# A change to a kernel

A Trainium2 kernel in raw Bass. Each change is traced through the code before it is run; then its result is given, and at the end why.

## The inputs

The reference program's inputs, by name, type and shape:

~~~text
x: float32 [32, 100, 256]
ctx_1024: float32 [32, 361, 256]
L0_xattn_Wq: float32 [256, 256]
L0_xattn_bq: float32 [256]
L0_xattn_Wk: float32 [256, 256]
L0_xattn_bk: float32 [256]
L0_xattn_Wv: float32 [256, 256]
L0_xattn_bv: float32 [256]
L0_xattn_gamma: float32 [256]
L0_xattn_beta: float32 [256]
L0_ffn_ln_g: float32 [256]
L0_ffn_ln_b: float32 [256]
L0_ffn_rW: float32 [256, 8]
L0_ffn_rb: float32 [8]
L0_ffn_W1: float32 [8, 256, 512]
L0_ffn_b1: float32 [8, 512]
L0_ffn_W2: float32 [8, 512, 256]
L0_ffn_b2: float32 [8, 256]
~~~

## The kernel

This version passes the check below. Parts that the changes do not touch are left out, as marked.

~~~python
import concourse.bass as bass
from concourse import mybir
from contextlib import ExitStack
FP32 = mybir.dt.float32
BF16 = mybir.dt.bfloat16
I32 = mybir.dt.int32
U32 = mybir.dt.uint32
ALU = mybir.AluOpType
ACT = mybir.ActivationFunctionType
AXIS = mybir.AxisListType
B, Q, D = 32, 100, 256
KEYS = 361
H, DH = 16, 16
E, HF = 8, 512
EPS = 1e-5
KT = 3
KPAD = KT * 128
LAST = KEYS - 2 * 128
# ... lines 19 to 22 left out
G = 4
# ... lines 24 to 32 left out
NT = (2 * B * Q + E * 127) // 128
ROW = D + 2
CH = 16
EARLY = 24
GROUPS = [slice(0, EARLY), slice(EARLY, B)]
class Batch:
    def __init__(self, turn, c):
        self.index = turn * 3 + c if c or isinstance(turn, int) else turn * 3
        self.slot = c % 3
        self.turn = turn + c // 3 if c // 3 else turn
        self.known = isinstance(turn, int)
    def valid(self):
        return not self.known or 0 <= self.index < B
class Tile:
    def __init__(self, turn, c):
        self.known = isinstance(turn, int)
        self.base, self.c = turn, c
        self.index = turn * 4 + c if c or self.known else turn * 4
        self.slot = c % 2
        self.ring = c % 4
        self.pair = turn * 2 + c // 2 if c // 2 or self.known else turn * 2
        self.turn = turn + c // 4 if c // 4 else turn
    def later(self, n):
        return Tile(self.base, self.c + n)
def after(eng, sem, value):
    if isinstance(value, int) and value <= 0:
        return
    eng.wait_ge(sem, value)
# ... lines 61 to 80 left out
    before = [o for o in others if o[0] < at(name, here)]
# ... lines 82 to 93 left out
def build(nc, x, ctx_t, wq_t, bq, wk_t, bk, wv_t, bv, gamma, beta, ln_g, ln_b, rw, rb, w1, b1, w2, b2,
          ident_d, route_c, sum_c, zscr, zf_d, odd_d, out):
    es = ExitStack()
    with es:
        def sem(name):
            return es.enter_context(nc.semaphore(name))
        def sb(stack, name, shape, dt=FP32):
            return stack.enter_context(nc.sbuf_tensor(name, shape, dt))
        def pb(stack, name, shape, dt=FP32):
            return stack.enter_context(nc.psum_tensor(name, shape, dt))
# ... lines 104 to 108 left out
        lnb_c = sb(es, "lnb_c", [128, 2])
        b1_s = sb(es, "b1_s", [128, E, 4])
        route_const, rw_scaled, shift_done, rb_shifted, b1_loaded, b1_shift, b1_shifted = (sem(k) for k in (
            "route_const", "rw_scaled", "shift_done", "rb_shifted", "b1_loaded", "b1_shift", "b1_shifted"))
        rb_s = sb(es, "rb_s", [Q, E])
        w1_s = sb(es, "w1_s", [128, 2, E, HF])
        ident = sb(es, "ident", [128, 128])
        mean0 = sb(es, "mean0", [Q, B])
        rstd0 = sb(es, "rstd0", [Q, B])
# ... lines 118 to 121 left out
        w1_loaded = sem("w1_loaded")
# ... lines 123 to 128 left out
        wt = sb(es, "wt", [Q, 2, B])
        ct = sb(es, "ct", [128, 3, 2, KPAD])
        k_part = sb(es, "k_part", [128, 3, 3, 2, KPAD], BF16)
# ... lines 132 to 138 stand in the diff
        def carve(flat, sizes):
            at, parts = 0, []
            for n in sizes:
# ... lines 142 to 161 left out
        route_step, exp_ready, picks_ready, sums_done = (sem(k) for k in ("route_step", "exp_ready", "picks_ready", "sums_done"))
# ... lines 163 to 174 left out
        def route_exponentials(act, group):
            part = GROUPS[group]
            act.wait_ge(exp_asked, group + 1)
            nc.scalar.activation(pr[:, part], big1[:, part], ACT.Exp).then_inc(exp_ready, 1)
# ... lines 179 to 199 left out
        def gates(dve, group):
# ... lines 201 to 206 left out
        def store_gates(sp, group):
            part = GROUPS[group]
            sp.wait_ge(gates_ready, 2 * group + 2)
            sp.dma_start(zf_d[part, :, D:ROW].rearrange("b q c -> q b c"), wq2[:, part]).then_inc(gates_stored, 16)
# ... lines 211 to 233 left out
        att = ExitStack()
        with att:
# ... lines 236 to 239 left out
            wv_s = sb(att, "wv_s", [128, 2, D])
            bq_s = sb(att, "bq_s", [128, 2])
            bk_s = sb(att, "bk_s", [128, 2])
            bv_s = sb(att, "bv_s", [128, D])
            row_c = [sb(att, f"row_c{k}", [Q, D]) for k in range(2)]
            drow = sb(att, "drow", [Q, D])
# ... lines 246 to 249 left out
            q_stack = sb(att, "q_stack", [128, 3, H, QPAD], BF16)
            v_neg = sb(att, "v_neg", [128, KT * H, DH])
            v_aug = sb(att, "v_aug", [128, 3, KT * H, 32])
            negmax = sb(att, "negmax", [Q, 3, H])
            m_rows = sb(att, "m_rows", [Q, 3 * H], BF16)
            m_rest = sb(att, "m_rest", [Q, H])
            m_part = sb(att, "m_part", [3 * H, Q], BF16)
            ident_bf = sb(att, "ident_bf", [Q, Q], BF16)
            zt_s = sb(att, "zt_s", [128, G * Q])
# ... lines 259 to 265 stand in the diff
            nmean = sb(att, "nmean", [Q, 1])
            nb = sb(att, "nb", [Q, 1])
            nb2 = sb(att, "nb2", [Q, 2])
            nb0 = sb(att, "nb0", [Q, B])
            td = sb(att, "td", [Q, D])
# ... lines 271 to 275 left out
            rstd2 = sb(att, "rstd2", [Q, 2])
            gain = sb(att, "gain", [Q, 1])
# ... lines 278 to 284 stand in the diff
            pj = [pb(att, f"pj{k}", [128, 512]) for k in range(2)]
            zt = pb(att, "zt", [128, 512])
            tr = pb(att, "tr", [128, 512])
# ... lines 288 to 291 left out
            z_loaded = [sem(f"z_loaded{k}") for k in range(3)]
# ... lines 293 to 299 left out
            s_row_done, max_done = sem("s_row_done"), sem("max_done")
            m_split, mt_done, m_copied = sem("m_split"), sem("mt_done"), sem("m_copied")
            s_t_done, exp_done, p_ready, pv_done = sem("s_t_done"), sem("exp_done"), sem("p_ready"), sem("pv_done")
            zt_copied, zrow_done, z_step = sem("zt_copied"), sem("zrow_done"), sem("z_step")
            zf_stored = [sem(f"zf_stored{k}") for k in range(3)]
            var_ready, var2_ready, rstd_ready, rstd2_ready = sem("var_ready"), sem("var2_ready"), sem("rstd_ready"), sem("rstd2_ready")
            u_ready, nb_ready, nb2_ready, gain_ready = sem("u_ready"), sem("nb_ready"), sem("nb2_ready"), sem("gain_ready")
            y_normalised, y_step, zf_ready = sem("y_normalised"), sem("y_step"), sem("zf_ready")
            stats_done, aggregated = sem("stats_done"), sem("aggregated")
            rstd0_ready, nb0_ready, td_ready, xbeta_ready = sem("rstd0_ready"), sem("nb0_ready"), sem("td_ready"), sem("xbeta_ready")
            zft_done, zft_copied, logits_done, logits_ready = sem("zft_done"), sem("zft_copied"), sem("logits_done"), sem("logits_ready")
# ... lines 311 to 320 left out
            def _(sp):
# ... lines 322 to 327 left out
                sp.dma_start(bv_s[:], bv.unsqueeze(0).broadcast_to([128, D])).then_inc(v_const, 16)
# ... lines 329 to 333 left out
                sp.dma_start(q_stack[ROWS:128].rearrange("r s h k -> r (s h k)").rearrange("r (a n) -> r a n", n=8 * QPAD),
                             pad_rows[:].unsqueeze(1).broadcast_to([128 - ROWS, 3 * H // 8, 8 * QPAD])).then_inc(stacks_padded, 16)
                sp.dma_start(ct[:, 2, :, 0:KEYS], ctx_t[2]).then_inc(ctx_loaded[2], 16)
                sp.wait_ge(pad_written, 3)
                def later_loads():
                    pad_keys(slice(1, 3), others_padded)
                    for dst, src in zip(row_c, (gamma, beta)):
                        sp.dma_start(dst[:], src.unsqueeze(0).broadcast_to([Q, D])).then_inc(tail_const, 16)
                def iteration(turn, i):
                    if isinstance(turn, int) and i == -1:
                        later_loads()
                    for s in range(NG):
                        early = moment(turn, i, s)
                        for n in due(turn, i, s, 4, "SP", "ctx"):
                            if n.known and n.index < 3:
                                continue
                            sp.wait_ge(v2_done, n.index - 2)
                            sp.wait_ge(v01_done, n.index - 2)
# ... lines 352 to 359 stand in the diff
                        for d in due(turn, i, s, -1, "SP", "zout"):
                            sp.wait_ge(z_step, Z_STEPS * d.index + Z_STEPS)
                            sp.dma_start(zscr[d.slot].rearrange("h q w -> q h w"), zn[:]).then_inc(z_stored[d.slot], 16)
                        for w in due(turn, i, s, 3, "SP", "q"):
                            sp.wait_ge(q_low_ready, w.index + 1)
                            after(sp, s_t_done, NG * w.index - NG * 2)
# ... lines 366 to 368 left out
                        for w in due(turn, i, s, 3, "SP", "k"):
                            sp.wait_ge(k_low_ready, w.index + 1)
                            after(sp, s_t_done, NG * w.index - NG * 2)
                            for g, p in enumerate(PROD):
                                sp.dma_start(k_stack[g:ROWS:len(PROD), w.slot].rearrange("r h k -> r (h k)"),
# ... lines 374 to 380 stand in the diff
                            store_gates(sp, 0)
                    if isinstance(turn, int) and i == 30:
# ... lines 383 to 388 stand in the diff
            @blk.gpsimd
            def _(pool):
# ... lines 391 to 393 left out
                for n, (dst, fill) in enumerate(((half[:], -0.5), (unit[:], 1.0), (v_aug[:, :, :, DH:32], 0.0), (v_aug[:, :, :, DH:DH + 1], 1.0))):
# ... lines 395 to 397 left out
                def inverse_deviation_x(k):
                    pool.wait_ge(ln0_step, 8 * (k + 1))
                    g.tensor_tensor(rstd0[:, X_PARTS[k]], ln0[0][:, X_PARTS[k]], half[:, 0:1].broadcast_to([Q, X_PARTS[k].stop - X_PARTS[k].start]), ALU.pow).then_inc(rstd0_ready, 1)
                inverse_deviation_x(0)
                def iteration(turn, i):
# ... lines 403 to 406 left out
                    for s in range(NG):
# ... lines 408 to 425 left out
                        for e in due(turn, i, s, -2, "POOL", "rstd2"):
                            pool.wait_ge(var2_ready, 3 * e.index + 3)
                            g.tensor_tensor(rstd2[:], var2[:], half[:], ALU.pow).then_inc(rstd2_ready, 1)
                            pool.wait_ge(rstd2_ready, e.index + 1)
                            g.tensor_tensor(nb2[:], nmean[:].broadcast_to([Q, 2]), rstd2[:], ALU.mult).then_inc(nb2_ready, 1)
                            g.tensor_tensor(gain[:], rstd2[:, 0:1], unit[:], ALU.add).then_inc(gain_ready, 1)
# ... lines 432 to 441 left out
                            g.tensor_tensor(q_rest[:], q_rest[:], q_part[:, a.slot, 0, :, 0:Q], ALU.subtract).then_inc(q_rest_ready, 1)
                        for e in due(turn, i, s, -2, "POOL", "u"):
# ... lines 444 to 450 stand in the diff
                            pool.wait_ge(rstd_ready, e.index + 1)
                            g.tensor_tensor(nb[:], nmean[:], rstd[:], ALU.mult).then_inc(nb_ready, 1)
# ... lines 453 to 456 left out
            def _(pe):
# ... lines 458 to 482 left out
                def project_keys(a, t):
# ... lines 484 to 488 left out
                    for c in range(2):
                        last = nc.tensor.matmul(pj[1][:, 0:KEYS], wk_s[:, c, t * 128:t * 128 + 128],
                                                ct[:, a.slot, c, 0:KEYS], start=(c == 0), stop=(c == 1))
                    last.then_inc(k_done, 1)
                def transpose_rows(a):
# ... lines 494 to 497 left out
                    for c in range(2):
                        last = nc.tensor.transpose(pj[0][:, c * Q:c * Q + Q], drow[:, c * 128:c * 128 + 128], ident[0:Q, 0:Q])
                    last.then_inc(dt_done, 1)
                def project_queries(a):
                    pe.wait_ge(dt_copied, a.index + 1)
                    wait_bank_free(pj_low, "q", a)
                    for t in range(2):
                        for c in range(2):
                            last = nc.tensor.matmul(pj[0][:, t * Q:t * Q + Q], wq_s[:, c, t * 128:t * 128 + 128],
                                                    dt_s[:, c, :], start=(c == 0), stop=(c == 1))
                    last.then_inc(q_done, 1)
                def project_values(b, kt):
# ... lines 510 to 516 left out
                    for c in range(2):
                        last = nc.tensor.matmul(bank[:, kt % 2 * D:kt % 2 * D + D], ct[:, b.slot, c, kt * 128:kt * 128 + 128],
                                                wv_s[:, c, :], start=(c == 0), stop=(c == 1))
                    if kt > 0:
                        last.then_inc((v01_done, v2_done)[kt - 1], 1)
                def score_rows(b, h):
# ... lines 523 to 527 left out
                    if h == 0 and b.known and b.index == 1:
                        pe.wait_ge(others_padded, 16)
                    after(pe, max_done, H * b.index + h - 1)
                    nc.tensor.matmul(s_row[h % 2][:, 0:KEYS], q_stack[0:MROW, b.slot, h, :],
                                     k_stack[0:MROW, b.slot, h, 0:KEYS], start=True, stop=True).then_inc(s_row_done, 1)
                def max_transposed(b):
                    pe.wait_ge(m_split, M_STEPS * (b.index + 1))
                    if b.known and b.index == 0:
                        pe.wait_ge(ident_ready, 1)
                    wait_bank_free(tr_users, "max", b)
                    nc.tensor.matmul(tr[0:3 * H, 0:Q], m_rows[:], ident_bf[:], start=True, stop=True).then_inc(mt_done, 1)
                def scores(b, g):
                    if g == 0:
                        pe.wait_ge(m_stacked[b.slot], 16 * b.turn + 16)
                    after(pe, exp_done, NG * b.index + g - 1)
                    kt = g % KT
                    for j in range(4):
                        h = 4 * (g // KT) + j
# ... lines 546 to 562 stand in the diff
                    for grp in range(G):
                        last = nc.tensor.transpose(tr[0:Q, grp * 128:grp * 128 + 128], zt_s[:, grp * Q:grp * Q + Q], ident[:])
                    last.then_inc(zrow_done, 1)
                def zf_transposed(f):
# ... lines 567 to 573 stand in the diff
                        pe.wait_ge(rw_scaled, 2)
                    pe.wait_ge(zft_copied, f.index + 1)
                    wait_bank_free(tr_users, "router", f)
                    for c in range(2):
                        last = nc.tensor.matmul(tr[0:Q, 256:256 + E], zft[:, c * Q:c * Q + Q], rw_s[:, c, :], start=(c == 0), stop=(c == 1))
                    last.then_inc(logits_done, 1)
                pe.wait_ge(memsets, 4)
                def iteration(turn, i):
# ... lines 582 to 589 stand in the diff
                        n, g = lagging(turn, i, s, SCORES_LAG)
                        if n.valid():
                            scores(n, g)
                        for kt in range(3):
                            for b in due(turn, i, s, 1, "PE", f"v{kt}"):
                                project_values(b, kt)
# ... lines 596 to 599 left out
                        b = Batch(turn, i + 1)
                        for h in ROW_SLOTS[s] if b.valid() else ():
# ... lines 602 to 608 left out
                        for b in due(turn, i, s, 1, "PE", "max"):
                            if b.known and b.index == 0:
                                pe.wait_ge(rb_shifted, 1)
                            max_transposed(b)
                        if isinstance(turn, int) and (i, s) == (-2, 6):
                            pe.wait_ge(route_const, 64)
# ... lines 615 to 620 stand in the diff
                pipeline(pe, iteration)
            @blk.scalar
            def _(act):
                def rows_copied(a):
                    act.wait_ge(dt_done, a.index + 1)
                    after(act, q_done, a.index)
                    nc.scalar.activation(dt_s[:, :, :].rearrange("p c k -> p (c k)"), pj[0][:, 0:2 * Q], ACT.Copy).then_inc(dt_copied, 1)
                def queries_high(a):
                    act.wait_ge(q_done, a.index + 1)
                    after(act, q_stacked[a.slot], STACK_LOADS * a.turn)
                    for t in range(2):
                        nc.scalar.activation(q_part[:, a.slot, 0, t, 0:Q], pj[0][:, t * Q:t * Q + Q], ACT.Identity,
                                             bias=bq_s[:, t:t + 1]).then_inc(qh_ready, 1)
                    after(act, q_low_ready, a.index)
                    for t in range(2):
                        nc.scalar.activation(q_rest[:, t], pj[0][:, t * Q:t * Q + Q], ACT.Identity,
                                             bias=bq_s[:, t:t + 1]).then_inc(q_full_ready, 1)
                def keys_high(a, t):
# ... lines 639 to 641 left out
                    nc.scalar.activation(k_part[:, a.slot, 0, t, 0:KEYS], pj[1][:, 0:KEYS], ACT.Identity,
                                         bias=bk_s[:, t:t + 1]).then_inc(kh_ready, 1)
                    if t == 0:
                        after(act, k_low_ready, a.index)
                    nc.scalar.activation(k_rest[:, t], pj[1][:, 0:KEYS], ACT.Identity,
                                         bias=bk_s[:, t:t + 1]).then_inc(k_full_ready, 1)
# ... lines 648 to 653 left out
                def normalised(b, dst, ready):
                    nc.scalar.activation(dst[:], x_all[:, b.index, :], ACT.Identity, bias=nb0[:, bass.ds(b.index, 1)],
                                         scale=rstd0[:, bass.ds(b.index, 1)]).then_inc(ready, 1)
                def normalise_u(b):
                    act.wait_ge(nb_ready, b.index + 1)
                    after(act, x2_step, b.index)
                    nc.scalar.activation(y[:], u[:], ACT.Identity, bias=nb[:], scale=rstd[:]).then_inc(y_normalised, 1)
# ... lines 661 to 676 stand in the diff
                act.dma_start(wq_s[:], wq_t).then_inc(q_const, 16)
                act.dma_start(bq_s[:], bq).then_inc(q_const, 16)
                act.dma_start(x_all[:, X_LOADS[1], :], xv[:, X_LOADS[1], :]).then_inc(x_loaded[1], 16)
# ... lines 680 to 682 left out
                act.dma_start(lnb_c[:], ln_b).then_inc(route_const, 16)
                act.wait_ge(rows_written, 2)
                nc.scalar.activation(warm[:], pad_rows[0:1, 0:1], ACT.Exp)
                act.wait_ge(k_const, 32)
                def iteration(turn, i):
                    if isinstance(turn, int) and i == -3:
                        act.wait_ge(q_const, 48)
                        nc.scalar.activation(ident_bf[:], ident[0:Q, 0:Q], ACT.Copy).then_inc(ident_ready, 1)
                    if isinstance(turn, int) and i in (1, 2):
                        act.wait_ge(nb0_ready, i + 1)
                    if isinstance(turn, int) and 27 <= i < 31:
                        for e in (2 * (i - 27), 2 * (i - 27) + 1):
                            act.dma_start(w1_s[:, :, e, :], w1[e].rearrange("(c p) f -> p c f", p=128)).then_inc(w1_loaded, 16)
                    if isinstance(turn, int) and 31 <= i < 34:
                        last = i - 2
                        act.wait_ge(s_t_done, NG * (last + 1))
                        for e in range(E)[3 * (last % 3):3 * (last % 3) + 3]:
                            act.dma_start(w2_s[:, e], w2[e].rearrange("(c p) f -> p c f", p=128)).then_inc(w2_loaded, 16)
                    if isinstance(turn, int) and i == 34:
                        act.wait_ge(pv_done, G * B)
                        act.dma_start(b2_s, b2.unsqueeze(0).broadcast_to([128, E, D])).then_inc(w2_loaded, 16)
# ... lines 704 to 706 left out
                    for s in range(NG):
                        early = moment(turn, i, s)
# ... lines 709 to 722 left out
                        for f in due(turn, i, s, -3, "ACT", "zft"):
                            act.wait_ge(zft_done, f.index + 1)
                            nc.scalar.activation(zft[:], tr[:, 0:2 * Q], ACT.Copy).then_inc(zft_copied, 1)
# ... lines 726 to 731 left out
                        for b in due(turn, i, s, 1, "ACT", "max"):
# ... lines 733 to 736 left out
                            nc.scalar.activation(m_part[:], tr[0:3 * H, 0:Q], ACT.Copy).then_inc(m_copied, 1)
# ... lines 738 to 740 left out
                        for b in due(turn, i, s, 1, "ACT", "m_high"):
                            act.wait_ge(max_done, H * b.index + H)
# ... lines 743 to 746 left out
                        for d in due(turn, i, s, -1, "ACT", "zt"):
                            act.wait_ge(pv_done, G * d.index + G)
                            after(act, zrow_done, d.index)
                            nc.scalar.activation(zt_s[:], zt[:, 0:G * Q], ACT.Copy).then_inc(zt_copied, 1)
# ... lines 751 to 758 left out
            def _(dve):
# ... lines 760 to 790 left out
                def values_biased(b, last):
                    after(dve, v_ready, b.index)
                    if last:
                        dve.wait_ge(v2_done, b.index + 1)
                        v.tensor_tensor(v_raw[:, 2 * H:3 * H, :].rearrange("p h d -> p (h d)"), pj[0][:, 0:D],
                                        bv_s[:, :], ALU.add).then_inc(v2_biased, 1)
                    else:
                        dve.wait_ge(v01_done, b.index + 1)
                        bias2 = bv_s[:, :].unsqueeze(1).broadcast_to([128, 2, D])
                        v.tensor_tensor(v_raw[:, 0:2 * H, :].rearrange("p (t h) d -> p t (h d)", t=2), pj[1][:, :].rearrange("p (t n) -> p t n", t=2),
# ... lines 801 to 805 left out
                def values_merged(b):
                    after(dve, pv_done, G * (b.index - 2))
                    dve.wait_ge(v_neg_ready, b.index + 1)
                    v.scalar_tensor_tensor(v_aug[:, b.slot, :, 0:DH], v_raw[:], 0.0, v_neg[:], ALU.max, ALU.add).then_inc(v_ready, 1)
                def row_max(b, h):
                    dve.wait_ge(s_row_done, H * b.index + h + 1)
                    if h == 0:
                        after(dve, m_split, M_STEPS * (b.index - 3) + 2)
# ... lines 814 to 820 stand in the diff
                    v.tensor_scalar(den[:], heads[:, :, DH], TINY, None, ALU.max).then_inc(z_step, 1)
                def z_reciprocal(b):
                    dve.wait_ge(z_step, Z_STEPS * b.index + 1)
                    v.reciprocal(rden[:], den[:]).then_inc(z_step, 1)
                def z_normalised(b):
                    dve.wait_ge(z_step, Z_STEPS * b.index + 2)
                    p = Batch(b.turn, b.slot - 1) if not b.known else Batch(0, b.index - 1)
                    if p.valid():
                        dve.wait_ge(z_stored[p.slot], 16 * p.turn + 16)
                    v.tensor_tensor(zn[:], heads[:, :, 0:DH], rden[:].unsqueeze(2).broadcast_to([Q, H, DH]),
                                    ALU.mult).then_inc(z_step, 1)
                def statistics(b, nth):
                    if nth == 0:
                        dve.wait_ge(u_ready, b.index + 1)
# ... lines 835 to 848 left out
                def add_logits(b):
                    dve.wait_ge(logits_done, b.index + 1)
                    v.tensor_tensor(logits[:, b.index, :], tr[0:Q, 256:256 + E], rb_s[:], ALU.add).then_inc(logits_ready, 1)
# ... lines 852 to 868 left out
                def iteration(turn, i):
                    for s in range(NG):
                        early = moment(turn, i, s)
# ... lines 872 to 884 left out
                        if isinstance(turn, int) and i in (-1, 0, 1) and s < X_PER[i]:
                            b0 = 12 + sum(X_PER[j] for j in range(-1, i)) + s
# ... lines 887 to 890 left out
                        if isinstance(turn, int) and (i, s) == (-1, 0):
# ... lines 892 to 895 left out
                            v.tensor_tensor(rb_s[:], rb_s[:], tr[0:Q, 0:E], ALU.add).then_inc(rb_shifted, 1)
                        if early("ask"):
                            dve.wait_ge(logits_ready, EARLY)
                            ask_exponentials(dve, 0)
                        if early("prob"):
                            probabilities(dve, 0)
# ... lines 902 to 907 stand in the diff
                            early_prefix()
                        if early("local"):
                            local_places(dve, pj[1], 0, cum[1][:, 15:15 + EARLY, :])
                        for m in range(4):
                            if early(f"lanes{m}"):
                                early_lanes(m)
                        b = Batch(turn, i + 1)
                        heads_now = ROW_SLOTS[s] if b.valid() else ()
# ... lines 916 to 954 left out
        with ffn:
            tile_hot = sb(ffn, "tile_hot", [Q, 4, CH, NT], BF16)
            moved = sb(ffn, "moved", [Q, 2, B, E])
            shift = sb(ffn, "shift", [Q, 2, B])
# ... lines 959 to 977 left out
            ys = sb(ffn, "ys", [128, 2, D])
            p_zt = pb(ffn, "p_zt", [128, 512])
            p_h = [pb(ffn, f"p_h{k}", [128, 512]) for k in range(2)]
            p_y = [pb(ffn, f"p_y{k}", [128, 512]) for k in range(2)]
# ... lines 982 to 990 left out
            w1_copied = sem("w1_copied")
            gate_ready, y_biased, down_done, y_ready = (sem(k) for k in ("gate_ready", "y_biased", "down_done", "y_ready"))
# ... lines 993 to 999 stand in the diff
                store_gates(sp, 1)
            N_W2 = 16 * (E + 1)
            def tiles(eng, step):
# ... lines 1003 to 1006 left out
                        step(Tile(turn, r))
                for k in range(NT - 9, NT):
# ... lines 1009 to 1025 stand in the diff
                    if n % CH == 0:
                        pe.wait_ge(number_ready, n // CH + 1)
                        pe.wait_ge(query_ready, n // CH + 1)
# ... lines 1029 to 1031 left out
                    last = nc.tensor.matmul(p_y[0][:, 0:2 * NT], hot, picked[:, n // CH, n % CH].rearrange("q a t -> q (a t)"),
                                            start=(n == 0), stop=(n == 2 * B - 1))
                last.then_inc(picked_done, 1)
                def rows_transposed(k):
                    pe.wait_ge(gathered[k.ring], 16 * k.turn + 16)
                    after(pe, zgt_copied, k.index)
                    for c in range(2):
                        last = nc.tensor.transpose(p_zt[:, c * 128:c * 128 + 128], zg[:, k.ring, c * 128:c * 128 + 128], ident[:])
                    last.then_inc(zgt_done, 1)
                def expert(k):
                    return pe.value_load(te_i[0:1, bass.ds(k.index, 1)], min_val=0, max_val=E - 1)
                def up(k):
# ... lines 1044 to 1046 left out
                    for j in range(4):
                        for c in range(2):
                            last = nc.tensor.matmul(p_h[k.slot][:, j * 128:j * 128 + 128],
                                                    w1_k[:, k.slot, c, j * 128:j * 128 + 128],
                                                    zgt[:, k.slot, c * 128:c * 128 + 128], start=(c == 0), stop=(c == 1))
                    last.then_inc(up_done, 1)
                def down(k, e):
                    after(pe, y_biased, k.index - 1)
                    for c in range(4):
                        pe.wait_ge(gelu_done, 4 * k.index + c + 1)
                        last = nc.tensor.matmul(p_y[k.slot][:, 0:D], hidt[:, k.slot, c * 128:c * 128 + 128], w2_s[:, bass.ds(e, 1), c, :].rearrange("p e f -> p (e f)"),
                                                start=(c == 0), stop=(c == 3))
                    last.then_inc(down_done, 1)
# ... lines 1060 to 1072 left out
            def _(act):
                route_exponentials(act, 1)
                act.wait_ge(cst_loaded, 32)
                for m in range(4):
                    act.wait_ge(tile_hot_ready, m + 1)
                    nc.scalar.activation(picked[:, m, :, 1, :], tile_hot[:, m], ACT.Copy, scale=query).then_inc(query_ready, 1)
# ... lines 1079 to 1082 left out
                def gelu(k):
# ... lines 1084 to 1086 left out
                    for j in range(4):
                        nc.scalar.activation(hidt[:, k.slot, j * 128:j * 128 + 128], p_h[k.slot][:, j * 128:j * 128 + 128], ACT.Gelu,
                                             bias=b1_k[:, k.slot, j:j + 1]).then_inc(gelu_done, 1)
# ... lines 1090 to 1099 left out
            def _(pool):
# ... lines 1101 to 1108 left out
                def gather(k):
                    pool.wait_ge(idx_g_ready, k.index + 1 if k.known else gathers[k.slot])
# ... lines 1111 to 1118 left out
                def step(k):
# ... lines 1120 to 1124 left out
                    pool.wait_ge(y_ready, k.index + 1 if k.known else scatters[k.slot])
# ... lines 1126 to 1136 left out
            def _(dve):
# ... lines 1138 to 1184 left out
                def to_places():
                    dve.wait_ge(picked_done, 1)
                    step(v.tensor_copy(idx_t[0][:], p_y[0][:, 0:NT]))
                    step(v.scalar_tensor_tensor(slot_c[:], idx_t[0][:], float(Q), p_y[0][:, NT:2 * NT], ALU.mult, ALU.add))
                    cd = slot_c[:]
                    step(v.tensor_scalar(idx_t[0][:], cd, float(B * Q), -float(B * Q), ALU.is_gt, ALU.mult))
                    step(v.tensor_tensor(idx_t[0][:], idx_t[0][:], cd, ALU.add))
                    step(v.tensor_scalar(idx_t[0][:], idx_t[0][:], -1.0, 0.0, ALU.add, ALU.max))
                    for c in range(4):
                        to_gather(Tile(0, c))
                    step(v.tensor_scalar(second[:], cd, float(B * Q), None, ALU.is_gt))
                    step(v.tensor_scalar(idx_t[1][:], cd, 0.0, float(4 * B * Q), ALU.is_equal, ALU.mult))
                    step(v.tensor_tensor(idx_t[1][:], idx_t[1][:], idx_t[0][:], ALU.add))
                def to_gather(k):
                    v.tensor_scalar(idx_g[:, k.ring:k.ring + 1], idx_t[0][:, bass.ds(k.index, 1)], 0.0, None, ALU.add).then_inc(idx_g_ready, 1)
                def gating(k):
                    dve.wait_ge(zgt_done, k.index + 1)
                    v.tensor_tensor(zg[:, k.ring, D + 1:D + 2], zg[:, k.ring, D + 1:D + 2], zg[:, k.ring, D:D + 1], ALU.subtract).then_inc(gate_ready, 1)
# ... lines 1203 to 1205 left out
                def weights(k):
                    e = dve.value_load(te_i[0:1, bass.ds(k.index, 1)], min_val=0, max_val=E - 1)
                    after(dve, up_done, k.index - 1)
                    for c in range(2):
                        v.tensor_scalar(w1_k[:, k.slot, c], w1_s[:, c, bass.ds(e, 1), :].rearrange("p e f -> p (e f)"), lng_c[:, c:c + 1], None, ALU.mult).then_inc(w1_copied, 1)
                    after(dve, gelu_done, 4 * (k.index - 1))
                    v.tensor_scalar(b1_k[:, k.slot], b1_s[:, bass.ds(e, 1), :].rearrange("p e f -> p (e f)"), 0.0, None, ALU.add).then_inc(b1_ready, 1)
                def result(k):
                    e = dve.value_load(te_i[0:1, bass.ds(k.index, 1)], min_val=0, max_val=E - 1)
                    after(dve, scattered[k.slot], 16 * k.pair)
# ... lines 1216 to 1218 left out
                    v.tensor_tensor(ys[:, k.slot], p_y[k.slot][:, 0:D], b2_s[:, bass.ds(e, 1), :].rearrange("p e f -> p (e f)"), ALU.add).then_inc(y_biased, 1)
                    dve.wait_ge(y_biased, k.index + 1)
                    v.tensor_scalar(ys[:, k.slot], ys[:, k.slot], gate[:, k.ring:k.ring + 1], None, ALU.mult).then_inc(y_ready, 1)
                def tile_step(k):
                    if not k.known or k.index >= 1:
                        result(k.later(-1))
                    if not k.known or k.index + 2 < NT:
                        weights(k.later(2))
                        gating(k.later(2))
                    if not k.known or k.index + 6 < NT:
# ... lines 1229 to 1241 stand in the diff
                tiles(dve, tile_step)
                result(Tile(0, NT - 1))
ROW_COUNTS = (2, 2, 2, 0, 2, 2, 2, 2, 2, 0, 0, 0)
PE_PLACE = {"v0": 1, "v1": 2, "v2": 0, "k0": 5, "k1": 10, "dt": 2, "q": 6, "z": 7, "zft": 3, "router": 6, "max": 12}
ACT_PLACE = {"drow": 1, "k0": 6, "k1": 11, "dt": 3, "q": 8, "q_mid": 9, "k_mid": 13, "zt": 5, "zft": 4, "td": 5, "u": 6, "y": 14, "max": 11, "m_high": 8, "m_mid": 10}
DVE_PLACE = {"stats": 4, "var": 5, "stats2": 9, "var2": 12, "v2": 0, "v01": 1, "v": 9, "logits": 6, "z": 7, "v_aug": 9}
# ... lines 1248 to 1254 stand in the diff
    import concourse.bacc as bacc
    from concourse.bass_utils import run_bass_kernel_spmd
    def lay(w):
        return np.ascontiguousarray(np.asarray(w).T.reshape(2, 128, D).transpose(1, 0, 2))
    order = np.arange(D).reshape(8, 2, DH).transpose(1, 2, 0).reshape(-1)
    p = {k.replace("L0_", ""): np.asarray(v) for k, v in inputs.items()}
    ctx = p["ctx_1024"]
    arrays = {
# ... lines 1263 to 1269 left out
        "w1": p["ffn_W1"], "b1": np.ascontiguousarray(p["ffn_b1"].reshape(E, 4, 128).transpose(2, 0, 1)), "w2": p["ffn_W2"], "b2": p["ffn_b2"],
# ... lines 1271 to 1276 left out
    args = {k: nc.dram_tensor("in_" + k, a.shape, mybir.dt.from_np(a.dtype), kind="ExternalInput").ap() for k, a in arrays.items()}
    args["zscr"] = nc.dram_tensor("zscr", [3, H, Q, DH], FP32, kind="Internal").ap()
    args["zf_d"] = nc.dram_tensor("zf_d", [B, Q, ROW], FP32, kind="Internal").ap()
    args["odd_d"] = nc.dram_tensor("odd_d", [B, Q, D], FP32, kind="Internal").ap()
    args["out"] = nc.dram_tensor("out_x", [B, Q, D], FP32, kind="ExternalOutput").ap()
# ... lines 1282 to 1284 left out
~~~

## The check

Each version is built for the chip and then run in the instruction-level simulator with its race detector on. The run must end, and the outputs must be finite and agree with the reference within bounds. A version can fail by a data race, a semaphore race, a deadlock, NaN or inf, wrong values, a read of memory that it has not written, or a refusal by the build. The simulator fills memory that was never written with NaN and refuses most reads of bytes that still belong to an earlier tile. The race detector takes semaphore waits and drains, with what follows from them, as order. Queue order serves between TensorE's matmuls and transposes, except in the row-tile case below; on another engine it does not order a compute instruction's write after an earlier compute instruction's read, whatever the distance. It also counts as data races, when nothing orders them, two engines on one PSUM bank and 32-partition quadrant, reads included; two matmuls from different row tiles of one tiling mode into one bank and quadrant; and two Pool instructions in which different Q7 cores both read or both write the same 16 partitions, the cores being counted from each operand's start partition. A wait on an engine's compute instruction covers its earlier compute instructions. Most reads of SBUF or PSUM bytes last written under another tensor's name are refused, padding included.

## Change 1, to the kernel above

~~~diff
--- before.py
+++ after.py
@@ -132,7 +132,7 @@
         k_rest = sb(es, "k_rest", [128, 2, KEYS])
         k_stack = sb(es, "k_stack", [128, 3, H, KPAD], BF16)
         v_raw = sb(es, "v_raw", [128, KT * H, DH])
-        p_t = sb(es, "p_t", [128, 2, KT, 4 * Q])
+        p_t = sb(es, "p_t", [128, 3, KT, 4 * Q])
         w2_s = k_stack[:].rearrange("p s h k -> p (s h k)")[:, 0:2 * E * 4 * D].bitcast(FP32).rearrange("p (e c f) -> p e c f", e=E, c=4)
         b2_s = p_t[:].rearrange("p a t k -> p (a t k)")[:, 0:E * D].rearrange("p (e f) -> p e f", e=E)
         lane_early = k_part[:].rearrange("p a s t k -> p (a s t k)")[0:Q, 0:2 * EARLY * 128].rearrange("q (c b w) -> q c b w", c=2, b=EARLY)
@@ -259,7 +259,7 @@
             den = sb(att, "den", [Q, H])
             rden = sb(att, "rden", [Q, H])
             zn = sb(att, "zn", [Q, H, DH])
-            z_in = sb(att, "z_in", [Q, 3, D])
+            z_in = sb(att, "z_in", [Q, D])
             u = sb(att, "u", [Q, D])
             y = sb(att, "y", [Q, D])
             xb = sb(att, "xb", [Q, D])
@@ -278,7 +278,7 @@
             warm = sb(att, "warm", [1, 1])
             half = sb(att, "half", [Q, 2])
             unit = sb(att, "unit", [Q, 1])
-            zf_s = sb(att, "zf_s", [Q, 3, D])
+            zf_s = sb(att, "zf_s", [Q, D])
             zft = sb(att, "zft", [128, 2 * Q])
             s_row = [pb(att, f"s_row{k}", [128, 512]) for k in range(2)]
             s_t = [pb(att, f"s_t{k}", [128, 512]) for k in range(2)]
@@ -352,8 +352,9 @@
                             sp.dma_start(ct[:, n.slot, :, 0:KEYS], ctx_t[n.index]).then_inc(ctx_loaded[n.slot], 16)
                         for d in due(turn, i, s, -1, "SP", "zin"):
                             sp.wait_ge(z_stored[d.slot], 16 * d.turn + 16)
+                            after(sp, u_ready, d.index)
                             rows = zscr[d.slot].rearrange("h q w -> (h q w)").rearrange("(r n) -> r n", n=D)
-                            sp.dma_start(z_in[:, d.slot], rows).then_inc(z_loaded[d.slot], 16)
+                            sp.dma_start(z_in[:], rows).then_inc(z_loaded[d.slot], 16)
                         for m in due(turn, i, s, 1, "SP", "max"):
                             sp.wait_ge(m_copied, m.index + 1)
                             sp.dma_start(q_stack[MROW:MROW + 3, m.slot, :, 0:Q], m_part[:]).then_inc(m_stacked[m.slot], 16)
@@ -374,7 +375,7 @@
                                              k_part[:, w.slot, p].rearrange("p t k -> p (t k)")).then_inc(k_stacked[w.slot], 16)
                         for f in due(turn, i, s, -3, "SP", "zf"):
                             sp.wait_ge(zf_ready, f.index + 1)
-                            sp.dma_start(zf_d[f.index, :, 0:D], zf_s[:, f.slot]).then_inc(zf_stored[f.slot], 16)
+                            sp.dma_start(zf_d[f.index, :, 0:D], zf_s[:]).then_inc(zf_stored[f.slot], 16)
                             sp.wait_ge(x2_step, f.index + 1)
                             sp.dma_start(out[f.index], x_all[:, f.index]).then_inc(x2_stored, 16)
                         if early("store"):
@@ -383,6 +384,7 @@
                         sp.wait_ge(k_low_ready, B)
                         sp.dma_start(cst, route_c).then_inc(cst_loaded, 16)
                         sp.dma_start(sums, sum_c).then_inc(cst_loaded, 16)
+                        sp.dma_start(b1_s[:], b1).then_inc(b1_loaded, 16)
                 pipeline(sp, iteration, last=9)
                 for k in range(3):
                     sp.wait_ge(zf_stored[k], 16 * len(range(k, B, 3)))
@@ -444,7 +446,7 @@
                             pool.wait_ge(td_ready, e.index + 1)
                             after(pool, y_step, 2 * e.index)
                             pool.wait_ge(z_loaded[e.slot], 16 * e.turn + 16)
-                            g.tensor_tensor(u[:], z_in[:, e.slot, :], td[:], ALU.add).then_inc(u_ready, 1)
+                            g.tensor_tensor(u[:], z_in[:], td[:], ALU.add).then_inc(u_ready, 1)
                         for e in due(turn, i, s, -2, "POOL", "rstd"):
                             pool.wait_ge(var_ready, 2 * e.index + 2)
                             g.tensor_tensor(rstd[:], var[:], half[:, 0:1], ALU.pow).then_inc(rstd_ready, 1)
@@ -546,17 +548,18 @@
                         last = nc.tensor.matmul(s_t[g % 2][:, j * Q:j * Q + Q], k_stack[:, b.slot, h, kt * 128:kt * 128 + 128],
                                                 q_stack[:, b.slot, h, 0:Q], start=True, stop=True)
                     last.then_inc(s_t_done, 1)
-                def values(b, quad):
-                    if quad == 0:
+                def values(b, half):
+                    if half == 0:
                         pe.wait_ge(v_ready, b.index + 1)
                         after(pe, zt_copied, b.index)
-                    pe.wait_ge(p_ready, G * b.index + quad + 1)
-                    for kt in range(KT):
-                        n = LAST if kt == KT - 1 else 128
-                        for j in range(4):
-                            last = nc.tensor.matmul(zt[32 * j:32 * j + 32, quad * Q:quad * Q + Q], v_aug[0:n, b.slot, kt * H + 4 * quad + j, :],
-                                                    p_t[0:n, quad % 2, kt, j * Q:j * Q + Q], start=(kt == 0), stop=(kt == KT - 1))
-                    last.then_inc(pv_done, 1)
+                    for quad in (2 * half, 2 * half + 1):
+                        pe.wait_ge(p_ready, G * b.index + quad + 1)
+                        for kt in range(KT):
+                            n = LAST if kt == KT - 1 else 128
+                            for j in range(4):
+                                last = nc.tensor.matmul(zt[32 * j:32 * j + 32, quad * Q:quad * Q + Q], v_aug[0:n, b.slot, kt * H + 4 * quad + j, :],
+                                                        p_t[0:n, (b.slot + quad) % 3, kt, j * Q:j * Q + Q], start=(kt == 0), stop=(kt == KT - 1))
+                        last.then_inc(pv_done, 1)
                 def z_rows(d):
                     pe.wait_ge(zt_copied, d.index + 1)
                     wait_bank_free(tr_users, "z", d)
@@ -567,7 +570,7 @@
                     pe.wait_ge(zf_ready, f.index + 1)
                     wait_bank_free(tr_users, "zft", f)
                     for c in range(2):
-                        last = nc.tensor.transpose(tr[:, c * Q:c * Q + Q], zf_s[:, f.slot, c * 128:c * 128 + 128], ident[0:Q, 0:Q])
+                        last = nc.tensor.transpose(tr[:, c * Q:c * Q + Q], zf_s[:, c * 128:c * 128 + 128], ident[0:Q, 0:Q])
                     last.then_inc(zft_done, 1)
                 def router(f):
                     if f.known and f.index == 0:
@@ -582,8 +585,8 @@
                     for s in range(NG):
                         early = moment(turn, i, s)
                         n, g = lagging(turn, i, s, VALUES_LAG)
-                        if n.valid() and g % KT == 0:
-                            values(n, g // KT)
+                        if n.valid() and g % (2 * KT) == KT:
+                            values(n, g // (2 * KT))
                         for t in range(2):
                             for a in due(turn, i, s, 3, "PE", f"k{t}"):
                                 project_keys(a, t)
@@ -615,6 +618,15 @@
                             for c in range(2):
                                 last = nc.tensor.matmul(tr[0:Q, 0:E], lnb_c[:, c:c + 1].broadcast_to([128, Q]), rw_in[:, c], start=(c == 0), stop=(c == 1))
                             last.then_inc(shift_done, 1)
+                        for e in range(E):
+                            if early(f"shift{e}"):
+                                pe.wait_ge(w1_loaded, 16 * E)
+                                pe.wait_ge(max_done, H * B)
+                                for j in range(4):
+                                    for c in range(2):
+                                        last = nc.tensor.matmul(s_row[1][:, 4 * e + j:4 * e + j + 1], w1_s[:, c, e, j * 128:j * 128 + 128],
+                                                                lnb_c[:, c:c + 1], start=(c == 0), stop=(c == 1))
+                                last.then_inc(b1_shift, 1)
                         if early("sum"):
                             pe.wait_ge(v01_biased, B)
                             sum_choices(pe, pj[1], 0)
@@ -661,16 +673,18 @@
                 def normalise_y(b):
                     act.wait_ge(nb2_ready, b.index + 1)
                     act.wait_ge(gain_ready, b.index + 1)
-                    after(act, zft_done, b.index - 2)
-                    after(act, zf_stored[b.slot], 16 * b.turn)
-                    nc.scalar.activation(zf_s[:, b.slot], y[:], ACT.Identity, bias=nb2[:, 1:2], scale=rstd2[:, 1:2]).then_inc(zf_ready, 1)
+                    p = Batch(b.turn, b.slot - 1) if not b.known else Batch(0, b.index - 1)
+                    if p.valid():
+                        act.wait_ge(zft_done, b.index)
+                        act.wait_ge(zf_stored[p.slot], 16 * p.turn + 16)
+                    nc.scalar.activation(zf_s[:], y[:], ACT.Identity, bias=nb2[:, 1:2], scale=rstd2[:, 1:2]).then_inc(zf_ready, 1)
                     nc.scalar.activation(x_all[:, b.index, :], y[:], ACT.Identity, bias=nb2[:, 0:1], scale=gain[:]).then_inc(x2_step, 1)
                 def exponentials(b, g):
                     quad, kt = g // KT, g % KT
                     act.wait_ge(s_t_done, NG * b.index + g + 1)
                     if kt == 0:
-                        after(act, pv_done, G * b.index + quad - 1)
-                    nc.scalar.activation(p_t[:, quad % 2, kt, :], s_t[g % 2][:, 0:4 * Q], ACT.Exp).then_inc(exp_done, 1)
+                        after(act, pv_done, G * b.index + quad - 2)
+                    nc.scalar.activation(p_t[:, (b.slot + quad) % 3, kt, :], s_t[g % 2][:, 0:4 * Q], ACT.Exp).then_inc(exp_done, 1)
                 xv = x.rearrange("b q d -> q b d")
                 act.dma_start(x_all[:, X_LOADS[0], :], xv[:, X_LOADS[0], :]).then_inc(x_loaded[0], 16)
                 act.dma_start(ident[:], ident_d).then_inc(q_const, 16)
@@ -814,7 +828,8 @@
                     v.tensor_reduce(negmax[:, b.slot, h:h + 1], s_row[h % 2][0:Q, 0:KEYS], AXIS.X, ALU.max, negate=True).then_inc(max_done, 1)
                 def guard(b, quad):
                     dve.wait_ge(exp_done, NG * b.index + KT * quad + KT)
-                    v.tensor_scalar(p_t[:, quad % 2], p_t[:, quad % 2], 0.0, None, ALU.max).then_inc(p_ready, 1)
+                    p = p_t[:, (b.slot + quad) % 3]
+                    v.tensor_scalar(p, p, 0.0, None, ALU.max).then_inc(p_ready, 1)
                 heads = tr[0:Q, :].rearrange("q (h w) -> q h w", w=32)
                 def z_denominator(b):
                     dve.wait_ge(zrow_done, b.index + 1)
@@ -902,6 +917,10 @@
                         for c in range(2):
                             if early(f"choose{c}"):
                                 choose(dve, 0, c)
+                        if early("bias"):
+                            dve.wait_ge(b1_loaded, 16)
+                            dve.wait_ge(b1_shift, E)
+                            v.tensor_tensor(b1_s[:].rearrange("p e j -> p (e j)"), b1_s[:].rearrange("p e j -> p (e j)"), s_row[1][:, 0:4 * E], ALU.add).then_inc(b1_shifted, 1)
                         if early("gates"):
                             gates(dve, 0)
                         if early("prefix"):
@@ -993,7 +1012,6 @@
             blk = ffn.enter_context(nc.Block())
             @blk.sync
             def _(sp):
-                sp.dma_start(b1_s[:], b1).then_inc(b1_loaded, 16)
                 sp.wait_ge(zeros_ready, 1)
                 sp.dma_start(odd_d.rearrange("b q d -> (b q d)").rearrange("(p r n) -> p r n", p=128, n=640),
                              zeros[:].unsqueeze(1).broadcast_to([128, B * Q * D // (128 * 640), 640])).then_inc(odd_zeroed, 16)
@@ -1009,17 +1027,7 @@
                     step(Tile(0, k))
             @blk.tensor
             def _(pe):
-                def shift_biases(experts):
-                    for e in experts:
-                        for j in range(4):
-                            for c in range(2):
-                                last = nc.tensor.matmul(p_y[1][:, 4 * e + j:4 * e + j + 1], w1_s[:, c, e, j * 128:j * 128 + 128],
-                                                        lnb_c[:, c:c + 1], start=(c == 0), stop=(c == 1))
-                    last.then_inc(b1_shift, 1)
-                pe.wait_ge(w1_loaded, 16 * E)
-                shift_biases(range(0, E // 2))
                 sum_choices(pe, p_r, 1)
-                shift_biases(range(E // 2, E))
                 pe.wait_ge(lanes_early, 4)
                 for n in range(2 * B):
                     c, b = n // B, n % B
@@ -1229,13 +1237,10 @@
                         to_gather(k.later(6))
                 dve.wait_ge(w2_loaded, N_W2)
                 dve.wait_ge(w1_loaded, 16 * E)
-                dve.wait_ge(b1_loaded, 16)
-                dve.wait_ge(b1_shift, 2)
-                v.tensor_tensor(b1_s[:].rearrange("p e j -> p (e j)"), b1_s[:].rearrange("p e j -> p (e j)"), p_y[1][:, 0:4 * E], ALU.add).then_inc(b1_shifted, 1)
+                to_places()
                 dve.wait_ge(b1_shifted, 1)
                 weights(Tile(0, 0))
                 weights(Tile(0, 1))
-                to_places()
                 for c in range(2):
                     gating(Tile(0, c))
                     to_gather(Tile(0, c + 4))
@@ -1248,7 +1253,7 @@
 POOL_PLACE = {"u": 2, "k_low": 13, "rstd": 3, "y": 4, "q_low": 10, "rstd2": 13, "t": 13, "k_rest": 12, "q_rest": 6, "m_rest": 9, "m_low": 11, "xb": 3}
 SP_PLACE = {"zf": 1, "ctx": 5, "q": 10, "k": 11, "zout": 3, "max": 6, "zin": 10}
 PLACE = {"PE": PE_PLACE, "ACT": ACT_PLACE, "DVE": DVE_PLACE, "POOL": POOL_PLACE, "SP": SP_PLACE}
-EARLY_PLACE = {"ask": 375, "exp": 383, "prob": 385, "choose0": 387, "choose1": 392, "gates": 395, "sum": 396, "prefix": 401, "local": 401, "lanes0": 401, "lanes1": 404, "lanes2": 404, "lanes3": 404, "store": 402}
+EARLY_PLACE = {"ask": 375, "exp": 383, "prob": 385, "choose0": 387, "choose1": 392, "gates": 395, "sum": 396, "prefix": 401, "local": 401, "lanes0": 401, "lanes1": 404, "lanes2": 404, "lanes3": 404, "store": 402, "shift0": 402, "shift1": 404, "shift2": 406, "shift3": 408, "shift4": 410, "shift5": 412, "shift6": 414, "shift7": 416, "bias": 429}
 TAIL = {"PE": {"z": 8, "zft": 5, "router": 7}, "ACT": {"td": 15, "u": 8, "y": 10, "zft": 5}, "DVE": {"z": 8, "stats": 5, "var": 7, "stats2": 8, "logits": 9}, "POOL": {"u": 3, "rstd": 4, "xb": 2, "y": 7, "rstd2": 12}, "SP": {"zout": 9, "zf": 3}}
 def kernel(**inputs):
     import numpy as np
~~~

### Trace

1. Hunks in order.
 - `p_t` gets three slots.
 - `z_in` and `zf_s` drop to one slot each.
 - SP `zin` gains `after(sp, u_ready, d.index)`; its write and the Pool read lose the slot index.
 - SP `zf` stores the single `zf_s`.
 - SP loads `b1_s` at i == 30, not in the second block.
 - PE `values` handles two quads per call, with p_t slot `(b.slot + quad) % 3`; its call test becomes `g % (2 * KT) == KT`.
 - `zft` reads the single `zf_s`.
 - PE gains eight `shift{e}` moments writing `s_row[1]` and incrementing `b1_shift`.
 - ACT `normalise_y` has new waits; `exponentials` waits for `quad - 2`.
 - DVE `guard` uses the new slot; a `bias` moment is added.
 - The second block loses the b1 load, the shift matmuls and the bias add, and `to_places` moves ahead of `weights`.
 - `EARLY_PLACE` gains nine entries.

2. p_t slots. Number quads globally n = 4b + quad. Since 4b ≡ b mod 3, the slot is n % 3 = (b.slot + quad) % 3, so batch boundaries are consistent: batch 0 uses 0,1,2,0 and batch 1 uses 1,2,0,1. Quad n overwrites quad n-3, whose read is finished at pv_done ≥ n-2. The wait `G * b.index + quad - 2` is exactly that. For n = 3 it is 1, and for n = 127 it is 125. The guard uses the same expression, waits for all three exps, and PE waits `p_ready` n+1. Every accessor agrees.

3. Does the paired call deadlock? Old calls came at g = 0,3,6,9; new ones at g = 3 (quads 0,1) and g = 9 (quads 2,3). Odd quads keep their place and even quads move to the next odd quad's place. Exp of quad 3 needs pv of quad 0, now issued where quad 1 was; the old rule made quad 3 need quad 1 at that very place. Exp of quad 4 needs quad 1, where the old rule needed the later quad 2. No `pv_done` wait on ACT reaches further into PE's future than before. `zt` waits for 4d+4, reached at the unchanged place of quad 3; `values_merged` waits for multiples of 4 likewise. The parameter `half` hides the buffer name only inside `values`, which does not use it.

4. z_in with one slot. `zin` for d waits u_ready ≥ d, meaning u of batch d-1 has read z_in, and only then issues the DMA. Pool's u waits `z_loaded[e.slot]` at 16·turn+16. For d = 0 the wait is skipped; for d = 1 it is 1. The u of d-1 stands at iteration d+1, place 2 (tail 3), and `zin` of d at iteration d+1, place 10. That u needs z_loaded of d-1, which SP issued an iteration earlier, so there is no cycle.

5. zf_s with one slot. For b ≥ 1, `normalise_y` waits zft_done ≥ b and zf_stored of the previous slot at 16·p.turn+16. b = 1: p = Batch(0, 0), value 16 on slot 0. b = 3: p = Batch(0, 2), turn 0, slot 2, value 16. b = 31: p index 30, slot 0, turn 10, value 176, the 11th store. In the loop with slot 0, `Batch(turn, -1)` gives slot 2 and turn-1, value 16·turn. Both readers, PE and DMA, are covered.
 Cycle? ACT y at place 14 with lag -2 would fall at iteration b+3, place 2, if such places carry over. The previous zf and zft stand at iteration b+2, places 1 and 3. With tail places, y of 31 comes at place 10, after zft of 30. SP's `x2_step` wait is met by the same ACT call that raised zf_ready.

6. Shift in `s_row[1]`. `max_done` ≥ H·B = 512 means DVE has read every row score, so the bank is free of row_max reads and row writes. `w1_loaded` ≥ 128 is the full count of eight DMAs. `lnb_c` is covered by PE's earlier `route_const` 64. The operands are the removed code's: 128×128 stationary, N = 1, fp32, columns 0..31. Each two-matmul group closes before the next starts, so clearing the bank's bits damages nothing, as the Trainium skill's PSUM page describes for groups not open together.

7. Are the moments placed after what PE itself must produce? `moment` is left out. Row scores of batch 31 are issued in iteration 30, and ACT issues w1 loads through iteration 30. `sum` at 396 already waits `v01_biased` B, which needs v1 of batch 31 at iteration 30, place 2; so 396 lies after that point. With NG = 12 and 396 a multiple of 12, it lies at iteration 31 or later if the scale is an iteration count plus place. Then 402 is at iteration 31, place 6, or later, after all 512 row scores. This PE wait does not depend on later PE work.

8. Is `bias` at 429 reached? It lies 33 places after `sum`. If `sum` is at iteration 31 or 32, place 0, then 429 is iteration 33 or 34, place 9, and the tail places run that far (logits 9). If `sum` were at iteration 33, 429 would be iteration 35, and an unreached moment would leave `b1_shifted` at 0 and hang the second block. The deciding code is left out; printed lines do not show this failure.

9. Bias add. DVE waits b1_loaded 16 (SP at i == 30, into its own `b1_s`) and b1_shift 8, the eight new increments. One operand is PSUM, one SBUF, output SBUF: legal. PE writes `s_row[1]` no more in that block in the printed lines. The only later read, `weights`, waits b1_shifted 1.

10. Second block. Removed on PE: the w1_loaded wait and the p_y[1] writes. PE reads `w1_k` there, not `w1_s`, and DVE still waits w1_loaded 128 before copying.
 `to_places` now precedes `weights`: can picked_done depend on weights? PE does the picks before any `up`, and those picks wait on number_ready, query_ready and lanes, none incremented by `weights`. No cycle.

11. Did the old b1_shifted wait also order earlier DVE writes, such as `te_i`, before `value_load`? It did, since a wait on an engine's compute instruction covers its earlier compute instructions. It is now already met. `to_places` stands in between as a chain of dependent `step` calls with read-after-write on `idx_t[0]`, so `step`, whose body is left out, must carry waits on DVE. Those waits come after the te_i writes and cover them.

12. Space. p_t grows by 4800 bytes per partition; z_in and zf_s give back 2048 each, so the first phase grows 704 and the second 4800. The total cannot be formed. The `b2_s` view needs 2048 of now 3600 elements, and its load waits pv_done 128.

13. Weighing. No race appears: the riskiest accesses are the single `zf_s`, closed by the `zft_done` and `zf_stored[p.slot]` waits, and `s_row[1]`, closed by `max_done`. What remains is the unseen reach of moment 429 and unseen space. The forecast is a pass, with a hang as the main alternative.

Verdict before the run: it passes the check (chance of passing: 77 in 100).

### Result

The version passed the check.

## Why change 1 passed

A near version failed with a data race:

~~~text
PsumBankConflict: PSUM bank conflict (core 0): PE WRITE(pj1) and the earlier DVE READ(pj1) both use PSUM bank 5, partitions 0-31, and nothing orders them: the earlier instruction is DVE instruction #1263 and engine PE is only synchronized with DVE instructions through #1260.
Prior Instruction I-6154 : DVE TensorCopy out=[dt.float32@ct_set+1664:[[2304, 100], [1, 192]]] in=[dt.float32@pj1_set+256:[[512, 100], [1, 192]]]  update:S[route_step]++1
[cut]
~~~

From that version to this one:

~~~diff
--- before.py
+++ after.py
@@ -622,7 +622,8 @@
                             if early(f"shift{e}"):
                                 pe.wait_ge(w1_loaded, 16 * E)
+                                pe.wait_ge(max_done, H * B)
                                 for j in range(4):
                                     for c in range(2):
-                                        last = nc.tensor.matmul(pj[1][:, 448 + 4 * e + j:449 + 4 * e + j], w1_s[:, c, e, j * 128:j * 128 + 128],
+                                        last = nc.tensor.matmul(s_row[1][:, 4 * e + j:4 * e + j + 1], w1_s[:, c, e, j * 128:j * 128 + 128],
                                                                 lnb_c[:, c:c + 1], start=(c == 0), stop=(c == 1))
                                 last.then_inc(b1_shift, 1)
@@ -920,5 +921,5 @@
                             dve.wait_ge(b1_loaded, 16)
                             dve.wait_ge(b1_shift, E)
-                            v.tensor_tensor(b1_s[:].rearrange("p e j -> p (e j)"), b1_s[:].rearrange("p e j -> p (e j)"), pj[1][:, 448:480], ALU.add).then_inc(b1_shifted, 1)
+                            v.tensor_tensor(b1_s[:].rearrange("p e j -> p (e j)"), b1_s[:].rearrange("p e j -> p (e j)"), s_row[1][:, 0:4 * E], ALU.add).then_inc(b1_shifted, 1)
                         if early("gates"):
                             gates(dve, 0)
~~~

The risky place is where the eight `shift{e}` moments write on PE. Each `[128, 512]` fp32 PSUM tensor fills one 2 KiB bank, so disjoint columns give no protection. By the check's rule and the Trainium skill's PSUM page, two engines on one bank and 32-partition quadrant must be ordered.

The near version wrote `pj[1][:, 448 + 4 * e + j:449 + 4 * e + j]`, columns 448 to 479. Its message names a DVE TensorCopy reading 192 columns of `pj1` from 256, so 256 to 447, with a `route_step` increment. Both use bank 5, partitions 0-31. PE was synchronized with DVE only through #1260, while the reader is #1263. The shift's one wait there, `pe.wait_ge(w1_loaded, 16 * E)`, counts DMA completions and, as the message shows, does not cover that DVE read.

This version writes `s_row[1]`. The DVE reads of that bank printed before the shift are `row_max`, each adding one to `max_done`. `pe.wait_ge(max_done, H * B)` waits for all 16 × 32 = 512. DVE next reads the bank in the bias add, after `dve.wait_ge(b1_shift, E)`, the eight shift increments. No printed line writes `s_row[1]` afterwards in that block.

Of the other reused buffers, `p_t` is held by `pv_done`, `z_in` by `u_ready`, and `zf_s` by `zft_done` and `zf_stored`.

On a chip. No chip run of this version is shown, and a pass in the simulator leaves that open.

The trace in hindsight. The forecast was right. Step 6 decided it: 512 `max_done` increments clear `s_row[1]` of DVE reads, the hazard the near version hit in `pj[1]`. The counts hold: quad waits 1 and 125, store value 176, growth 4800 - 4096 = 704 bytes.

Steps 7, 8 and 11 rested on left-out lines: where moments fall, and what `step` waits for. Step 12 left the space total open. The pass settles that the build found room and that `bias` at 429 was reached, since the second block waits for `b1_shifted` 1. It also shows no reported race on `te_i`, though not which wait inside `step` orders it.

To carry over. When matmuls are moved into a PSUM tensor that another engine still reads, list that engine's reads of the whole bank, not of the columns, and find the wait that covers the last one.
